# A change to a kernel

A Trainium2 kernel in raw Bass. Each change is traced through the code before it is run; then its result is given, and at the end why.

## The inputs

The reference program's inputs, by name, type and shape:

~~~text
x: float32 [128, 32, 128]
cond_1024: float32 [128, 128]
mask_BxSxSx11_ik0: int32 [128, 32, 32, 11]
L0_cond_W_self: float32 [128, 256]
L0_cond_b_self: float32 [128]
L0_cond_w_bias: float32 [11]
L0_cond_b_bias: float32 []
L0_cond_Wq: float32 [2, 128, 128]
L0_cond_bq: float32 [2, 128]
L0_cond_Wk: float32 [2, 128, 128]
L0_cond_bk: float32 [2, 128]
L0_cond_Wout: float32 [2, 16, 8, 128]
L0_cond_bout: float32 [2, 128]
L1_cond_Wqkv: float32 [128, 384]
L1_cond_Wproj: float32 [128, 128]
L1_cond_bproj: float32 [128]
L1_cond_W1: float32 [128, 512]
L1_cond_b1: float32 [512]
L1_cond_W2: float32 [512, 128]
L1_cond_b2: float32 [128]
L1_cond_g1: float32 [128]
L1_cond_be1: float32 [128]
L1_cond_g2: float32 [128]
L1_cond_be2: float32 [128]
L1_cond_Wada: float32 [128, 768]
L1_cond_bada: float32 [768]
L2_cond_ada_w: float32 [128, 768]
L2_cond_ada_b: float32 [768]
L2_cond_ssm_w1: float32 [128, 128]
L2_cond_ssm_b1: float32 [128]
L2_cond_ssm_w2: float32 [128, 128]
L2_cond_ssm_b2: float32 [128]
L2_cond_ff_w1: float32 [128, 256]
L2_cond_ff_b1: float32 [256]
L2_cond_ff_w2: float32 [256, 128]
L2_cond_ff_b2: float32 [128]
L3_cond_g1_w: float32 [128, 128]
L3_cond_g1_b: float32 [128]
L3_cond_b1_w: float32 [128, 128]
L3_cond_b1_b: float32 [128]
L3_cond_a1_w: float32 [128, 128]
L3_cond_a1_b: float32 [128]
L3_cond_g2_w: float32 [128, 128]
L3_cond_g2_b: float32 [128]
L3_cond_b2_w: float32 [128, 128]
L3_cond_b2_b: float32 [128]
L3_cond_a2_w: float32 [128, 128]
L3_cond_a2_b: float32 [128]
L3_cond_ln1_g: float32 [128]
L3_cond_ln1_b: float32 [128]
L3_cond_ln2_g: float32 [128]
L3_cond_ln2_b: float32 [128]
L3_cond_qkv_w: float32 [128, 384]
L3_cond_qkv_b: float32 [384]
L3_cond_proj_w: float32 [128, 128]
L3_cond_proj_b: float32 [128]
L3_cond_fc1_w: float32 [128, 512]
L3_cond_fc1_b: float32 [512]
L3_cond_fc2_w: float32 [512, 128]
L3_cond_fc2_b: float32 [128]
~~~

## The kernel

This version passes the check below. Parts that the changes do not touch are left out, as marked.

~~~python
from contextlib import ExitStack
import numpy as np
import concourse.bass as bass
from concourse import mybir
F32 = mybir.dt.float32
BF16 = mybir.dt.bfloat16
I32 = mybir.dt.int32
ALU = mybir.AluOpType
ACT = mybir.ActivationFunctionType
AX_X = mybir.AxisListType.X
P = 128
B, S, D = 128, 32, 128
L = 11
NONGT = 20
H, HD = 16, 8
GH = 4
NG = H // GH
STREAMS = 2
T = 4
BT = P // S
NB = T * BT
C = T * P
NIT = B * S // (C * STREAMS)
VW = HD + 1
# ... lines 25 to 27 left out
PAIRS = 2
BLOCKS = [
# ... lines 30 to 36 left out
NBLK = len(BLOCKS)
# ... lines 38 to 58 left out
        ("L3_cond_g2_w", 1), ("L3_cond_b2_w", 1), ("L3_cond_a2_w", 1)]
ATTN_OF_BLOCK = {0: 2, 4: 3}
NATT = 4
def list_fills():
# ... lines 63 to 71 stand in the diff
            a = ATTN_OF_BLOCK[j]
            names += [f"q a{a}", f"k a{a}", f"v a{a}", f"oA a{a}", f"oB a{a}", f"oT a{a}"]
        else:
            names += [f"h{j}.{u}" for u in range(hidden)]
        names += [f"y{j}", f"yT{j}"]
    return names
FILLS = list_fills()
NF = len(FILLS)
FILL = {name: n for n, name in enumerate(FILLS)}
# ... lines 81 to 125 stand in the diff
            return ctx.enter_context(nc.sbuf_tensor(name, shape, dt))
        def sem(name):
            return ctx.enter_context(nc.semaphore(name))
        def per_stream(make, name, *args):
            return [make(f"{name}_{s}", *args) for s in range(STREAMS)]
        ident = sb("ident", [P, P])
        ident16 = sb("ident16", [P, P], BF16)
# ... lines 133 to 143 left out
        causal = sb("causal", [P, S], BF16)
# ... lines 145 to 167 left out
        edge = per_stream(sb, "edge", [P, 2, T, S])
# ... lines 169 to 171 left out
        xn = per_stream(sb, "xn", [P, BT, D])
        xm0 = per_stream(sb, "xm0", [P, C])
        xm = per_stream(sb, "xm", [P, C])
        xT = xm0
        sfT = xm
# ... lines 177 to 182 left out
        qT = [per_stream(sb, f"qT{i}", [P, C]) for i in range(2)]
        kbd = [per_stream(sb, f"kbd{i}", [P, NB * GH * S]) for i in range(2)]
        v = [per_stream(sb, f"v{i}", [P, T, D]) for i in range(2)]
        vbd = [per_stream(sb, f"vbd{i}", [P, T * H, BT, VW]) for i in range(2)]
        prob_g = per_stream(sb, "prob_g", [P, NG, T * GH, S])
        prob = per_stream(sb, "prob", [P, NG, T * GH, S])
        probT = [[k[:].rearrange("p (g q n) -> p g q n", g=NG, n=S) for k in ks] for ks in kbd]
        adj_w = [q[:].rearrange("p g q m -> p (g q m)")[:, 0:T * S * L].rearrange("p (m l) -> p m l", l=L) for q in prob]
        mx = per_stream(sb, "mx", [P, NG, T * GH])
        recip = per_stream(sb, "recip", [P, 2, H // 2 * BT])
# ... lines 193 to 211 left out
        score = ctx.enter_context(nc.psum_tensor("score", [P, NG, NB * S], F32))
# ... lines 213 to 232 left out
        x_stored = per_stream(sem, "x_stored")
        filled = per_stream(sem, "filled")
# ... lines 235 to 237 left out
        q_ready = per_stream(sem, "q_ready")
        v_ready = per_stream(sem, "v_ready")
        kbd_ready = per_stream(sem, "kbd_ready")
        vbd_ready = per_stream(sem, "vbd_ready")
        exped = per_stream(sem, "exped")
# ... lines 243 to 250 left out
        biased = per_stream(sem, "biased")
        maxed = per_stream(sem, "maxed")
        shifted = per_stream(sem, "shifted")
        turned = per_stream(sem, "turned")
        recip_ready = per_stream(sem, "recip_ready")
# ... lines 256 to 261 stand in the diff
        veps_ready = per_stream(sem, "veps_ready")
        rstd_ready = per_stream(sem, "rstd_ready")
        xn_ready = per_stream(sem, "xn_ready")
        scaled = per_stream(sem, "scaled")
# ... lines 266 to 268 left out
        carrier = sem("carrier")
        scored = sem("scored")
        x_tok = t_in["x"].rearrange("(c t b) n f -> c t n b f", t=T, b=BT)
        out_tok = out.rearrange("(c t b) n f -> c t n b f", t=T, b=BT)
        adj_tok = t_in["mask_BxSxSx11_ik0"].rearrange("b n m l -> (b n) (m l)").rearrange(
            "(c t p) e -> c p t e", t=T, p=P)
        cond_tok = t_in["cond_1024"].rearrange("(c t b) f -> c t b f", t=T, b=BT)
        def vec(name, k=0):
            return cols[:, ROW[name] + k:ROW[name] + k + 1]
        def bank(s, name):
            return work[s][FILL[name] % 2]
        def count(it, per, k):
            return it[0] * per + (it[1] * per + k)
        def await_fill(eng, it, s, name):
            eng.wait_ge(filled[s], count(it, NF, FILL[name] + 1))
        def await_x(eng, it, s, k):
            eng.wait_ge(x_ready[s], count(it, NBLK + 1, k + 1))
        read_by = {"xT": (xT_ready, 1, 1), "qcT": (qcT_ready, 1, 1), "self": (sf_ready, 2, 2),
                   "self01": (out_step, 2, 1), "self23": (out_step, 2, 2)}
        for a_ in range(NATT):
# ... lines 289 to 291 left out
            read_by[f"oA a{a_}"] = (o_ready, 2 * NATT, 2 * a_ + 1)
            read_by[f"oB a{a_}"] = (o_ready, 2 * NATT, 2 * a_ + 2)
        for j_, a_ in ATTN_OF_BLOCK.items():
            read_by[f"oT a{a_}"] = (oT_ready, 2, a_ - 1)
        for j_ in range(NBLK):
            read_by[f"xn{j_}"] = (scaled, NBLK, j_ + 1)
            read_by[f"y{j_}"] = (y_ready, NBLK, j_ + 1)
            read_by[f"yT{j_}"] = (x_ready, NBLK + 1, j_ + 3)
            for u_ in range(BLOCKS[j_][2]):
                read_by[f"h{j_}.{u_}"] = (h_ready, NHID, HIDDEN_BEFORE[j_] + u_ + 1)
        def await_bank(eng, it, s, name):
            n = FILL[name]
            if n < 2:
                await_x(eng, it, s, 0)
# ... lines 306 to 327 stand in the diff
        def k_weight(a):
            return {0: wT[:, 4, :], 1: wT[:, 5, :], 2: w["L1_cond_Wqkv"][:, 0, D:2 * D],
                    3: w["L3_cond_qkv_w"][:, 0, D:2 * D]}[a]
        def v_weight(a):
            return {0: wT[:, 6, :], 1: wT[:, 7, :], 2: w["L1_cond_Wqkv"][:, 0, 2 * D:3 * D],
                    3: w["L3_cond_qkv_w"][:, 0, 2 * D:3 * D]}[a]
        def modw(j):
            layer, second = BLOCKS[j][1], j % 2
            if layer == 3:
                n = ("g2", "b2", "a2") if second else ("g1", "b1", "a1")
                return [wmod[f"L3_cond_{q}_w"] for q in n]
            m = wmod["L1_cond_Wada" if layer == 1 else "L2_cond_ada_w"]
            return [m[:, (3 * second + k) * D:(3 * second + k + 1) * D] for k in (1, 0, 2)]
        def modb(j):
            layer, second = BLOCKS[j][1], j % 2
# ... lines 343 to 353 left out
        DOWN = [None, "L1_cond_W2", "L2_cond_ssm_w2", "L2_cond_ff_w2", None, "L3_cond_fc2_w"]
        PROJ = {0: "L1_cond_Wproj", 4: "L3_cond_proj_w"}
        SETUP_BANKS = [work[0][0], work[0][1], work[1][0], work[1][1], score[:, 0], score[:, 1],
# ... lines 357 to 359 left out
        def _(sp):
            def load_inputs(c, s):
                for t in range(T):
                    sp.dma_start(x_in[s][S * t:S * t + S], x_tok[c, t]).then_inc(x_loaded[s], 16)
                for t in range(T):
                    src = cond_tok[c, t].unsqueeze(0).broadcast_to([S, BT, D])
                    sp.dma_start(q_in[s][S * t:S * t + S], src).then_inc(q_loaded[s], 16)
                sp.dma_start(adj[s][:].rearrange("p (t m) l -> p t (m l)", t=T), adj_tok[c]).then_inc(adj_loaded[s], 16)
            sp.dma_start(cond_in[:], t_in["cond_1024"]).then_inc(vec_loaded, 16)
            for name, k in VECTORS:
                src = t_in[name]
                if len(src.shape) == 2:
                    src = src.rearrange("a n -> (a n)")
                sp.dma_start(rows[ROW[name]:ROW[name] + k, :], src.rearrange("(k n) -> k n", k=k)).then_inc(vec_loaded, 16)
# ... lines 374 to 383 left out
            for s in range(STREAMS):
                sp.sem_inc(x_stored[s], 16 * T)
            def stage(it, kind, a, s):
                if kind == "stats" and a == 0:
                    await_x(sp, it, s, 1)
                    load_inputs((it[0] * STREAMS + STREAMS + s) % (NIT * STREAMS), s)
                if kind == "store":
                    await_x(sp, it, s, NBLK + 1)
# ... lines 392 to 398 stand in the diff
                sp.wait_ge(x_loaded[s], 16 * T * (NIT + 1))
                sp.wait_ge(q_loaded[s], 16 * T * (NIT + 1))
                sp.wait_ge(adj_loaded[s], 16 * (NIT + 1))
        @block.gpsimd
        def _(pool):
            pool.dma_start(wb[:], t_in["L0_cond_w_bias"].unsqueeze(0).broadcast_to([P, L])).then_inc(bcast_loaded, 16)
            pool.dma_start(bb[:], t_in["L0_cond_b_bias"].rearrange("(a b) -> a b", a=1).broadcast_to([P, 1])).then_inc(bcast_loaded, 16)
            pool.dma_start(bout[:].rearrange("p a f -> p (a f)"),
                           t_in["L0_cond_bout"].rearrange("a f -> (a f)").unsqueeze(0).broadcast_to([P, 2 * D])
# ... lines 408 to 416 left out
            for s in range(STREAMS):
                pool.memset(prob_g[s][:], 0.0).then_inc(const_step, 1)
# ... lines 419 to 423 left out
            pool.tensor_tensor(bout_sum[:], bout[:, 0], bout[:, 1], ALU.add).then_inc(const_step, 1)
            pool.wait_ge(sig_ready, 1)
            pool.tensor_tensor(siluT[:], condT[:], sig[:], ALU.mult).then_inc(silu_ready, 1)
            pool.wait_ge(const_step, 13)
            pool.wait_ge(mod_ready, NBLK + 1)
            def stage(it, kind, a, s):
                if kind == "graph_in":
                    pool.wait_ge(q_loaded[s], count(it, 16 * T, 16 * T))
                    pool.wait_ge(flag_ready[s], count(it, 1, 1))
                    pool.tensor_tensor(q_in[s][:], q_in[s][:], row_flag[s][:].unsqueeze(2).broadcast_to([P, BT, D]),
                                       ALU.mult).then_inc(qm_ready[s], 1)
                    await_x(pool, it, s, 0)
                    pool.sem_inc(carrier, 1)
                    mine = mod[:, :, bass.ds(it[0] * (STREAMS * NB) + (it[1] * STREAMS + s) * NB, NB)]
                    pool.tensor_copy(mod_t[s][:], mine).then_inc(modc_ready[s], 1)
                    pool.wait_ge(modc_ready[s], count(it, 2, 1))
# ... lines 440 to 455 stand in the diff
                    pool.wait_ge(veps_ready[s], count(it, NBLK, a + 1))
                    pool.tensor_tensor(rstd[s][:], veps[s][:], neg_half[:], ALU.pow).then_inc(rstd_ready[s], 1)
# ... lines 458 to 464 stand in the diff
            act.wait_ge(setup_filled, 1)
            act.activation(condT[:], SETUP_BANKS[0][:, 0:B], ACT.Copy).then_inc(cond_ready, 1)
            act.activation(sig[:], SETUP_BANKS[0][:, 0:B], ACT.Exp, scale=-1.0).then_inc(cond_ready, 1)
# ... lines 468 to 480 left out
            def stage(it, kind, a, s):
                if kind == "graph_in":
                    await_fill(act, it, s, "xT")
# ... lines 484 to 496 stand in the diff
                    width = NONGT if a < 2 else S
                    await_fill(act, it, s, f"k a{a}")
                    keys = bank(s, f"k a{a}")[:].rearrange("p (b m) -> p b m", m=S)[:, :, 0:width]
                    blocks = kbd[a % 2][s][:, 0:NB * GH * width].rearrange("p (b h m) -> p b h m", h=GH, m=width)
                    for h in range(GH):
# ... lines 502 to 518 stand in the diff
                    act.activation(oT[s][:], bank(s, f"oT a{att}")[:], ACT.Identity,
                                   bias=zero_col[:] if att == 2 else vec("L3_cond_qkv_b", 2)).then_inc(oT_ready[s], 1)
                if kind == "hidden":
                    for u in range(BLOCKS[a][2]):
                        await_fill(act, it, s, f"h{a}.{u}")
                        f = ACT.Gelu if BLOCKS[a][3] == "Gelu" else ACT.Gelu_apprx_tanh
                        act.activation(hT[s][u], bank(s, f"h{a}.{u}")[:], f, bias=vec(HID_BIAS[a], u)
                                       ).then_inc(h_ready[s], 1)
# ... lines 527 to 533 stand in the diff
            dve.wait_ge(const_step, 6)
            dve.tensor_copy(ident16[:], ident[:]).then_inc(ident16_ready, 1)
            dve.tensor_copy(col[:], col_i[:]).then_inc(masks_step, 1)
# ... lines 537 to 540 left out
            dve.tensor_tensor(quad[:], part[:, 0:S], part32[:], ALU.subtract).then_inc(masks_step, 1)
            head8 = col[:, 0:S].rearrange("p (h d) -> p h d", d=HD)[:, :, 0]
            dve.tensor_tensor(head_lo[:], part32[:, 0:GH], head8, ALU.subtract).then_inc(masks_step, 1)
            dve.wait_ge(masks_step, 5)
            dve.tensor_scalar(head_hi[:], head_lo[:], float(HD), None, ALU.is_lt).then_inc(masks_step, 1)
            dve.tensor_scalar(head_mask[:], head_lo[:], 0.0, None, ALU.is_ge).then_inc(masks_step, 1)
            dve.wait_ge(masks_step, 7)
            dve.tensor_tensor(head_mask[:], head_mask[:], head_hi[:], ALU.mult).then_inc(masks_step, 1)
# ... lines 549 to 552 left out
            dve.tensor_scalar(causal[:], later[:], CAUSAL, None, ALU.mult).then_inc(masks_step, 1)
            dve.wait_ge(cond_ready, 2)
            dve.tensor_scalar(sig[:], sig[:], 1.0, None, ALU.add).then_inc(cond_ready, 1)
            dve.wait_ge(cond_ready, 3)
            dve.reciprocal(sig[:], sig[:]).then_inc(sig_ready, 1)
# ... lines 558 to 560 left out
            dve.tensor_scalar(qb_col[:, 3:4], vec("L3_cond_qkv_b", 0), SCALE, None, ALU.mult).then_inc(masks_step, 1)
# ... lines 562 to 565 left out
            for j in range(NBLK):
                ps = SETUP_BANKS[3 + j]
# ... lines 568 to 578 left out
                if BLOCKS[j][1] < 3:
                    last = dve.tensor_scalar(gate, ps[:, 2 * B:3 * B], gt_b, None, ALU.add)
                else:
                    dve.wait_ge(alpha_ready, j - 3)
                    last = dve.tensor_scalar(gate, alpha[:, j - 4], 0.1, None, ALU.mult)
                if j in GAIN:
                    dve.tensor_scalar(scale, sc1[:, j], g, None, ALU.mult)
                    last = dve.scalar_tensor_tensor(out=shift, in0=sc1[:, j], scalar=be, in1=shift, op0=ALU.mult, op1=ALU.add)
                last.then_inc(mod_ready, 1)
            dve.memset(mod[:, :, B:B + NB], 0.0).then_inc(mod_ready, 1)
            for s in range(STREAMS):
                dve.memset(mx[s][:], 0.0).then_inc(x_ready[s], 1)
            def stage(it, kind, a, s):
                def chain(sem_, per, k):
                    dve.wait_ge(sem_, count(it, per, k))
                if kind == "graph_in":
                    dve.wait_ge(x_loaded[s], count(it, 16 * T, 16 * T))
                    dve.tensor_reduce(row_sum[s][:], x_in[s][:], AX_X, ALU.add).then_inc(rsum_ready[s], 1)
                    chain(rsum_ready[s], 1, 1)
                    dve.tensor_scalar(row_flag[s][:], row_sum[s][:], 0.0, None, ALU.not_equal).then_inc(flag_ready[s], 1)
                if kind == "edges":
                    dve.wait_ge(bcast_loaded, 16 * 3)
                    dve.wait_ge(adj_loaded[s], count(it, 16, 16))
                    dve.tensor_tensor(adj_w[s][:], adj[s][:], wb[:].unsqueeze(1).broadcast_to([P, T * S, L]),
                                      ALU.mult).then_inc(adjw_ready[s], 1)
                    dve.tensor_reduce(c_sum[s][:], adj[s][:], AX_X, ALU.add).then_inc(edge_step[s], 1)
                    dve.wait_ge(adjw_ready[s], count(it, 1, 1))
                    dve.tensor_reduce(u_sum[s][:], adj_w[s][:], AX_X, ALU.add).then_inc(edge_step[s], 1)
                    chain(edge_step[s], 4, 1)
                    dve.tensor_scalar(c_sum[s][:], c_sum[s][:], 0.0, NEG, ALU.is_gt, ALU.mult).then_inc(edge_step[s], 1)
                    chain(edge_step[s], 4, 2)
                    dve.tensor_scalar(u_sum[s][:], u_sum[s][:], bb[:], None, ALU.add).then_inc(edge_step[s], 1)
                    chain(edge_step[s], 4, 4)
                    dve.scalar_tensor_tensor(out=edge[s][:, 0].rearrange("p t m -> p (t m)"), in0=c_sum[s][:], scalar=-NEG,
                                             in1=u_sum[s][:], op0=ALU.add, op1=ALU.add).then_inc(edge_ready[s], 1)
                    chain(edge_ready[s], 2, 1)
# ... lines 615 to 679 stand in the diff
                if kind == "stats":
                    await_x(dve, it, s, a + 1)
                    for t in range(T):
                        dve.bn_stats(stats[s][:, t], x[s][:, t]).then_inc(stats_ready[s], 1)
                    chain(stats_ready[s], T * NBLK, T * a + T)
# ... lines 685 to 687 left out
                    chain(mv_ready[s], T * NBLK, T * a + T)
                    dve.tensor_scalar(veps[s][:], mv[s][:, :, 1], EPS[a], None, ALU.add).then_inc(veps_ready[s], 1)
                if kind == "norm":
                    dve.wait_ge(rstd_ready[s], count(it, NBLK, a + 1))
                    for t in range(T):
                        last = dve.tensor_scalar(xn[s][:, t], x[s][:, t], mv[s][:, t, 0:1], rstd[s][:, t:t + 1],
                                                 ALU.subtract, ALU.mult)
                        last.then_inc(xn_ready[s], 1)
                if kind == "modulate":
# ... lines 697 to 699 left out
                    await_fill(dve, it, s, f"xn{a}")
                    ps = bank(s, f"xn{a}")[:].rearrange("p (b n) -> p b n", n=S)
                    dve.tensor_tensor(xm0[s][:].rearrange("p (b n) -> p b n", n=S), ps,
                                      m[:, 3 * a].unsqueeze(2).broadcast_to([P, NB, S]), ALU.mult).then_inc(scaled[s], 1)
                    chain(scaled[s], NBLK, a + 1)
                    dve.tensor_tensor(xm[s][:].rearrange("p (b n) -> p b n", n=S), xm0[s][:].rearrange("p (b n) -> p b n", n=S),
                                      m[:, 3 * a + 1].unsqueeze(2).broadcast_to([P, NB, S]), ALU.add).then_inc(xm_ready[s], 1)
                if kind in ("project", "down"):
                    await_fill(dve, it, s, f"y{a}")
                    dve.scalar_tensor_tensor(out=yT[s].rearrange("p (b n) -> p b n", n=S),
                                             in0=bank(s, f"y{a}")[:].rearrange("p (b n) -> p b n", n=S),
                                             scalar=vec(OUT_BIAS[a]), in1=mod_b[s][:, 3 * a + 2].unsqueeze(2).broadcast_to([P, NB, S]),
                                             op0=ALU.add, op1=ALU.mult).then_inc(y_ready[s], 1)
                if kind == "residual":
                    await_fill(dve, it, s, f"yT{a}")
                    dve.tensor_tensor(x[s][:].rearrange("p t f -> p (t f)"), bank(s, f"yT{a}")[:],
                                      x[s][:].rearrange("p t f -> p (t f)"), ALU.add).then_inc(x_ready[s], 1)
# ... lines 717 to 723 stand in the diff
            pe.wait_ge(const_step, 6)
            pe.wait_ge(vec_loaded, 16 * (len(VECTORS) + 1))
            pe.transpose(SETUP_BANKS[0][:, 0:B], cond_in[:], ident[:])
            pe.transpose(SETUP_BANKS[0][:, B:B + NROWS], rows[:], ident[0:NROWS, 0:NROWS]).then_inc(setup_filled, 1)
            pe.wait_ge(raw_loaded, 16 * 4)
            for g in range(2):
                for k in range(4):
                    last = pe.transpose(SETUP_BANKS[1 + g][:, k * D:(k + 1) * D], raw[:, 4 * g + k], ident[:])
                last.then_inc(setup_filled, 1)
# ... lines 733 to 735 left out
            for j in range(NBLK):
                for k, wk in enumerate(modw(j)):
                    last = pe.matmul(SETUP_BANKS[3 + j][:, k * B:(k + 1) * B], wk, siluT[:] if BLOCKS[j][1] < 3 else condT[:],
                                     start=True, stop=True)
                last.then_inc(setup_filled, 1)
            pe.wait_ge(w_loaded, 16 * len(DIRECT))
            pe.wait_ge(wT_ready, 2)
            pe.wait_ge(ident16_ready, 1)
# ... lines 744 to 752 stand in the diff
                for b in range(n):
                    last = pe.transpose(bank(s, name)[:, b * D:(b + 1) * D], src[:, (first + b) * P:(first + b + 1) * P],
                                        ident[:])
                last.then_inc(filled[s], 1)
            def stage(it, kind, a, s):
                if kind == "graph_in":
                    pe.wait_ge(x_loaded[s], count(it, 16 * T, 16 * T))
                    await_bank(pe, it, s, "xT")
                    to_features(s, "xT", x_in[s], True)
# ... lines 762 to 832 stand in the diff
                    pe.wait_ge(o_ready[s], count(it, 2 * NATT, 2 * att + 2))
                    to_features(s, f"oT a{att}", o[0][s], False)
                if kind == "project":
                    att = ATTN_OF_BLOCK[a]
                    await_bank(pe, it, s, f"y{a}")
                    pe.wait_ge(oT_ready[s], count(it, 2, att - 1))
                    pe.matmul(bank(s, f"y{a}")[:], w[PROJ[a]][:, 0], oT[s][:], start=True, stop=True).then_inc(filled[s], 1)
                if kind == "hidden":
                    pe.wait_ge(xm_ready[s], count(it, NBLK, a + 1))
                    for u in range(BLOCKS[a][2]):
                        await_bank(pe, it, s, f"h{a}.{u}")
                        pe.matmul(bank(s, f"h{a}.{u}")[:], w[UP[a]][:, 0, u * D:(u + 1) * D], xm[s][:], start=True, stop=True
                                  ).then_inc(filled[s], 1)
                if kind == "down":
                    await_bank(pe, it, s, f"y{a}")
                    nh = BLOCKS[a][2]
                    for u in range(nh):
                        pe.wait_ge(h_ready[s], count(it, NHID, HIDDEN_BEFORE[a] + u + 1))
                        last = pe.matmul(bank(s, f"y{a}")[:], w[DOWN[a]][:, u], hT[s][u], start=(u == 0), stop=(u == nh - 1))
                    last.then_inc(filled[s], 1)
                if kind == "residual":
                    await_bank(pe, it, s, f"yT{a}")
                    pe.wait_ge(y_ready[s], count(it, NBLK, a + 1))
                    to_tokens(s, f"yT{a}", yT[s], 0, BT)
# ... lines 857 to 863 stand in the diff
    import concourse.bacc as _bacc
    from concourse import mybir as _mybir
    from concourse.bass_utils import run_bass_kernel_spmd as _run
    nc = _bacc.Bacc("TRN2", target_bir_lowering=False, num_devices=1)
    arrays, args = {}, {}
    for name, value in inputs.items():
# ... lines 870 to 874 left out
    out = nc.dram_tensor("out_x", (B, S, D), _mybir.dt.float32, kind="ExternalOutput").ap()
# ... lines 876 to 878 left out
~~~

## The check

Each version is built for the chip and then run in the instruction-level simulator with its race detector on. The run must end, and the outputs must be finite and agree with the reference within bounds. A version can fail by a data race, a semaphore race, a deadlock, NaN or inf, wrong values, a read of memory that it has not written, or a refusal by the build. The simulator fills memory that was never written with NaN and refuses most reads of bytes that still belong to an earlier tile.

## Change 1, to the kernel above

~~~diff
--- before.py
+++ after.py
@@ -63,9 +63,7 @@
     names = ["xT", "qcT", "self"]
     for d in range(2):
         names += [f"q a{d}", f"k a{d}", f"v a{d}"]
-    for d in range(2):
-        names += [f"oA a{d}", f"oB a{d}"]
-    names += ["self01", "self23"]
+    names += ["oA a0", "oB a0", "self01", "self23", "oA a1", "oB a1"]
     for j, (kind, _, hidden, _) in enumerate(BLOCKS):
         names.append(f"xn{j}")
         if kind == "attn":
@@ -81,45 +79,52 @@
 assert NF % 2 == 0
 HIDDEN_BEFORE = [sum(b[2] for b in BLOCKS[:j]) for j in range(NBLK + 1)]
 NHID = HIDDEN_BEFORE[-1]
+def by_pair(kind, a):
+    return [(kind, a * PAIRS + pair) for pair in range(PAIRS)]
 def list_stages():
-    stages = [("graph_in", 0), ("edges", 0)]
-    stages += [("qkv", 0), ("qkv", 1), ("scores", 0), ("softmax", 0), ("scores", 1), ("turn", 0), ("values", 0),
-               ("softmax", 1), ("turn", 1), ("values", 1)]
-    stages.append(("graph_out", 0))
+    stages = [("graph_in", 0), ("self", 0), ("edges", 0)]
+    stages += [("keys", 0), ("values_in", 0), ("keys", 1), ("values_in", 1), *by_pair("scores", 0),
+               *by_pair("softmax", 0), *by_pair("scores", 1), *by_pair("turn", 0), *by_pair("values", 0),
+               ("self_out", 0), *by_pair("softmax", 1), *by_pair("turn", 1), *by_pair("values", 1), ("graph_out", 0)]
     for j, (kind, *_rest) in enumerate(BLOCKS):
         stages += [("stats", j), ("norm", j), ("modulate", j)]
         if kind == "attn":
             a = ATTN_OF_BLOCK[j]
-            stages += [("qkv", a), ("scores", a), ("softmax", a), ("turn", a), ("values", a),
-                       ("gather", j), ("project", j)]
+            stages += [("keys", a), ("values_in", a), *by_pair("scores", a), *by_pair("softmax", a),
+                       *by_pair("turn", a), *by_pair("values", a), ("gather", j), ("project", j)]
         else:
             stages += [("hidden", j), ("down", j)]
         stages.append(("residual", j))
     stages.append(("store", 0))
     return stages
 STAGES = list_stages()
-HEAD = 5
-LAG = 7
-def order():
+HEAD = 4
+MERGE = {
+    "tensor": ("000000000000101010101010101010101010101010101010101010101010101010101010101010101010101010"
+               "10101010101010101010101010101010101010101010101010101010101010111111111111"),
+    "vector": ("000000000000101010101010101010101010101010101010101010101010101010101010101010101010101010"
+               "10101010101010101010101010101010101010101010101010101010101010111111111111"),
+    "scalar": ("000000000000101010101010101010101010101010101010101010101010101010101010101010101010101010"
+               "10101010101010101010101010101010101010101010101010101010101010111111111111"),
+    "gpsimd": ("000000000000101010101010101010101010101010101010101010101010101010101010101010101010101010"
+               "10101010101010101010101010101010101010101010101010101010101010111111111111"),
+}
+MERGE["sync"] = MERGE["vector"]
+def order(merge):
     first = [(*st, 0, 0) for st in STAGES[HEAD:]] + [(*st, 0, 1) for st in STAGES[:HEAD]]
     second = [(*st, 1, 0) for st in STAGES]
-    out = []
-    for n in range(len(STAGES) + LAG):
-        if n < len(STAGES):
-            out.append(first[n])
-        if n >= LAG:
-            out.append(second[n - LAG])
-    return out
+    streams = [iter(first), iter(second)]
+    assert merge.count("0") == merge.count("1") == len(STAGES)
+    return [next(streams[int(s)]) for s in merge]
 PROLOGUE = [(*st, 0, 0) for st in STAGES[:HEAD]]
-ORDER = order()
+ORDERS = {engine: order(merge) for engine, merge in MERGE.items()}
 def score_uses(stages):
-    return [(a, s, ahead) for kind, a, s, ahead in stages if kind == "scores"]
-USES = score_uses(ORDER)
-SLOT = {(a, s): (n, ahead) for n, (a, s, ahead) in enumerate(USES)}
+    return [(q, s, ahead) for kind, q, s, ahead in stages if kind == "scores"]
+USES = score_uses(ORDERS["tensor"])
+SLOT = {(q, s): (n, ahead) for n, (q, s, ahead) in enumerate(USES)}
 NSLOT = len(USES)
 EARLY = len(score_uses(PROLOGUE))
-assert not EARLY or USES[-1][1:] == (0, 1)
-assert USES[-1][0] == NATT - 1 or EARLY
+assert all(use[1:] == (0, 1) for use in USES[NSLOT - EARLY:])
 def build(nc, t_in, out):
     with ExitStack() as ctx:
         def sb(name, shape, dt=F32):
@@ -256,6 +261,7 @@
         o_ready = per_stream(sem, "o_ready")
         osum_step = per_stream(sem, "osum_step")
         out_step = per_stream(sem, "out_step")
+        gsum_ready = per_stream(sem, "gsum_ready")
         x_ready = per_stream(sem, "x_ready")
         stats_ready = per_stream(sem, "stats_ready")
         mv_ready = per_stream(sem, "mv_ready")
@@ -306,22 +312,25 @@
             else:
                 signal, per, k = read_by[FILLS[n - 2]]
                 eng.wait_ge(signal[s], count(it, per, k))
-        def await_score_bank(eng, it, a, s, pair):
-            n, ahead = SLOT[a, s]
-            pa, ps, before = USES[n - 1]
-            if it[1] < ahead and n == NSLOT - EARLY:
+        def await_score_bank(eng, it, q, s):
+            n, ahead = SLOT[q, s]
+            same = [m for m in range(NSLOT) if USES[m][0] % PAIRS == q % PAIRS]
+            m = same[same.index(n) - 1]
+            wraps = m >= n
+            pq, ps, before = USES[m]
+            if it[1] < ahead and wraps | (m < NSLOT - EARLY):
                 return
-            if n == 0 and not before:
+            if wraps and not before:
                 await_x(eng, it, ps, 0)
                 return
-            it = (it[0], it[1] - ahead + before - (n == 0))
-            if pa < 2:
-                eng.wait_ge(biased[ps], count(it, 2 * PAIRS, pa * PAIRS + pair + 1))
+            it = (it[0], it[1] - ahead + before - wraps)
+            if pq < 2 * PAIRS:
+                eng.wait_ge(biased[ps], count(it, 2 * PAIRS, pq + 1))
             else:
-                eng.wait_ge(shifted[ps], count(it, NATT * PAIRS, pa * PAIRS + pair + 1))
-        def await_pair(eng, it, a, s, pair):
-            n, ahead = SLOT[a, s]
-            eng.wait_ge(scored, count((it[0], it[1] - ahead), NSLOT * PAIRS, (EARLY + n) * PAIRS + pair + 1))
+                eng.wait_ge(shifted[ps], count(it, NATT * PAIRS, pq + 1))
+        def await_scores(eng, it, q, s):
+            n, ahead = SLOT[q, s]
+            eng.wait_ge(scored, count((it[0], it[1] - ahead), NSLOT, EARLY + n + 1))
         def q_weight(a):
             return {0: wT[:, 2, :], 1: wT[:, 3, :], 2: w["L1_cond_Wqkv"][:, 0, 0:D],
                     3: w["L3_cond_qkv_w"][:, 0, 0:D]}[a]
@@ -392,7 +401,7 @@
                     for t in range(T):
                         sp.dma_start(out_tok[it[0] * STREAMS + s, t], x[s][S * t:S * t + S]).then_inc(x_stored[s], 16)
             with sp.Fori(0, NIT) as it:
-                for kind, a, s, ahead in ORDER:
+                for kind, a, s, ahead in ORDERS["sync"]:
                     stage((it, ahead), kind, a, s)
             for s in range(STREAMS):
                 sp.wait_ge(x_stored[s], 16 * T * (NIT + 1))
@@ -440,16 +449,14 @@
                     pool.sem_inc(carrier, 1)
                     pool.tensor_copy(mod_b[s][:].rearrange("p j (b t) -> p j b t", b=BT),
                                      mod_t[s][:].rearrange("p j (t b) -> p j b t", b=BT)).then_inc(modc_ready[s], 1)
-                if kind == "qkv":
+                if kind == "values_in":
                     pool.wait_ge(v_ready[s], count(it, NATT, a + 1))
                     pool.tensor_tensor(vbd[a % 2][s][:, :, :, 0:HD],
                                        v[a % 2][s][:].rearrange("p t (h d) -> p (t h) d", d=HD).unsqueeze(2).broadcast_to([P, T * H, BT, HD]),
                                        seq_mask[:].unsqueeze(1).unsqueeze(3).broadcast_to([P, T * H, BT, HD]),
                                        ALU.mult).then_inc(vbd_ready[s], 1)
-                if kind == "graph_out":
-                    pool.wait_ge(o_ready[s], count(it, 2 * NATT, 4))
-                    pool.tensor_tensor(o[0][s][:], o[0][s][:], o[1][s][:], ALU.add).then_inc(osum_step[s], 1)
-                    pool.wait_ge(osum_step[s], count(it, 2, 1))
+                if kind == "self_out":
+                    pool.wait_ge(o_ready[s], count(it, 2 * NATT, 2))
                     pool.tensor_tensor(o[0][s][:], o[0][s][:], bout_sum[:].unsqueeze(1).broadcast_to([P, BT, D]),
                                        ALU.add).then_inc(osum_step[s], 1)
                 if kind == "stats":
@@ -458,7 +465,7 @@
             for kind, a, s, ahead in PROLOGUE:
                 stage((0, ahead), kind, a, s)
             with pool.Fori(0, NIT) as it:
-                for kind, a, s, ahead in ORDER:
+                for kind, a, s, ahead in ORDERS["gpsimd"]:
                     stage((it, ahead), kind, a, s)
         @block.scalar
         def _(act):
@@ -484,13 +491,14 @@
                     act.activation(xT[s][:], bank(s, "xT")[:], ACT.Copy).then_inc(xT_ready[s], 1)
                     await_fill(act, it, s, "qcT")
                     act.activation(qcT[s][:], bank(s, "qcT")[:], ACT.Copy).then_inc(qcT_ready[s], 1)
+                if kind == "self":
                     await_fill(act, it, s, "self")
                     act.activation(sfT[s][:], bank(s, "self")[:], ACT.Identity, bias=vec("L0_cond_b_self")
                                    ).then_inc(sf_ready[s], 1)
                     act.activation(sfP[s][:].rearrange("p (b t n) -> p b t n", b=BT, t=T),
                                    bank(s, "self")[:].rearrange("p (t b n) -> p b t n", b=BT, t=T),
                                    ACT.Identity, bias=vec("L0_cond_b_self")).then_inc(sf_ready[s], 1)
-                if kind == "qkv":
+                if kind == "keys":
                     await_fill(act, it, s, f"q a{a}")
                     act.activation(qT[a % 2][s][:], bank(s, f"q a{a}")[:], ACT.Identity, scale=SCALE, bias=qb_col[:, a:a + 1]
                                    ).then_inc(q_ready[s], 1)
@@ -502,17 +510,18 @@
                         last = act.activation(blocks[:, :, h], keys, ACT.Identity, scale=head_mask[:, h:h + 1],
                                               bias=kb_head[:, a, h:h + 1])
                     last.then_inc(kbd_ready[s], 1)
+                if kind == "values_in":
                     await_fill(act, it, s, f"v a{a}")
                     act.activation(v[a % 2][s][:].rearrange("p t f -> p (t f)"), bank(s, f"v a{a}")[:], ACT.Copy
                                    ).then_inc(v_ready[s], 1)
                 if kind == "softmax":
-                    for pair in range(PAIRS):
-                        act.wait_ge(shifted[s], count(it, NATT * PAIRS, a * PAIRS + pair + 1))
-                        if a < 2:
-                            e = prob_g[s][:, 2 * pair:2 * pair + 2, :, 0:NONGT].rearrange("p g q m -> p (g q) m")
-                        else:
-                            e = prob[s][:, 2 * pair:2 * pair + 2]
-                        act.activation(e, e, ACT.Exp).then_inc(exped[s], 1)
+                    pair = a % PAIRS
+                    act.wait_ge(shifted[s], count(it, NATT * PAIRS, a + 1))
+                    if a < 2 * PAIRS:
+                        e = prob_g[s][:, 2 * pair:2 * pair + 2, :, 0:NONGT].rearrange("p g q m -> p (g q) m")
+                    else:
+                        e = prob[s][:, 2 * pair:2 * pair + 2]
+                    act.activation(e, e, ACT.Exp).then_inc(exped[s], 1)
                 if kind == "gather":
                     att = ATTN_OF_BLOCK[a]
                     await_fill(act, it, s, f"oT a{att}")
@@ -527,7 +536,7 @@
             for kind, a, s, ahead in PROLOGUE:
                 stage((0, ahead), kind, a, s)
             with act.Fori(0, NIT) as it:
-                for kind, a, s, ahead in ORDER:
+                for kind, a, s, ahead in ORDERS["scalar"]:
                     stage((it, ahead), kind, a, s)
         @block.vector
         def _(dve):
@@ -615,65 +624,61 @@
                     dve.transpose(edge[s][:, 1].rearrange("p t m -> p (t m)"), edge[s][:, 0].rearrange("p t m -> p (t m)")
                                   ).then_inc(edge_ready[s], 1)
                 if kind == "softmax":
-                    step = a * PAIRS
-                    n = NATT * PAIRS
-                    if a < 2:
-                        pg = prob_g[s]
+                    pair, graph = a % PAIRS, a < 2 * PAIRS
+                    groups = slice(2 * pair, 2 * pair + 2)
+                    await_scores(dve, it, a, s)
+                    if graph:
                         if a == 0:
                             chain(edge_ready[s], 2, 2)
-                        src = [pg[:, 2 * q:2 * q + 2, :, 0:NONGT].rearrange("p g q m -> p (g q) m") for q in range(PAIRS)]
-                        dst = src
+                        for g in (2 * pair, 2 * pair + 1):
+                            last = dve.tensor_tensor(
+                                prob_g[s][:, g, :, 0:NONGT].rearrange("p (t h) m -> p t h m", t=T),
+                                score[:, g, 0:T * GH * NONGT].rearrange("p (t h m) -> p t h m", t=T, m=NONGT),
+                                edge[s][:, a // PAIRS, :, 0:NONGT].unsqueeze(2).broadcast_to([P, T, GH, NONGT]), ALU.add)
+                        last.then_inc(biased[s], 1)
+                        chain(biased[s], 2 * PAIRS, a + 1)
+                        src = dst = prob_g[s][:, groups, :, 0:NONGT].rearrange("p g q m -> p (g q) m")
                     else:
-                        src = [score[:, 2 * q:2 * q + 2].rearrange("p g (q m) -> p (g q) m", m=S) for q in range(PAIRS)]
-                        dst = [prob[s][:, 2 * q:2 * q + 2].rearrange("p g q m -> p (g q) m") for q in range(PAIRS)]
-                    width = NONGT if a < 2 else S
-                    for pair in range(PAIRS):
-                        await_pair(dve, it, a, s, pair)
-                        if a < 2:
-                            for g in (2 * pair, 2 * pair + 1):
-                                last = dve.tensor_tensor(
-                                    pg[:, g, :, 0:NONGT].rearrange("p (t h) m -> p t h m", t=T),
-                                    score[:, g, 0:T * GH * NONGT].rearrange("p (t h m) -> p t h m", t=T, m=NONGT),
-                                    edge[s][:, a, :, 0:NONGT].unsqueeze(2).broadcast_to([P, T, GH, NONGT]), ALU.add)
-                            last.then_inc(biased[s], 1)
-                            chain(biased[s], 2 * PAIRS, PAIRS * a + pair + 1)
-                        dve.tensor_reduce(mx[s][:, 2 * pair:2 * pair + 2].rearrange("p g q -> p (g q)"), src[pair], AX_X,
-                                          ALU.max).then_inc(maxed[s], 1)
-                        chain(maxed[s], n, step + pair + 1)
-                        m = mx[s][:, 2 * pair:2 * pair + 2].rearrange("p g q -> p (g q)").unsqueeze(2)
-                        dve.tensor_tensor(dst[pair], src[pair], m.broadcast_to([P, 2 * NB, width]), ALU.subtract
-                                          ).then_inc(shifted[s], 1)
+                        src = score[:, groups].rearrange("p g (q m) -> p (g q) m", m=S)
+                        dst = prob[s][:, groups].rearrange("p g q m -> p (g q) m")
+                    m = mx[s][:, groups].rearrange("p g q -> p (g q)")
+                    dve.tensor_reduce(m, src, AX_X, ALU.max).then_inc(maxed[s], 1)
+                    chain(maxed[s], NATT * PAIRS, a + 1)
+                    dve.tensor_tensor(dst, src, m.unsqueeze(2).broadcast_to([P, 2 * NB, NONGT if graph else S]),
+                                      ALU.subtract).then_inc(shifted[s], 1)
                 if kind == "turn":
-                    step = a * PAIRS
-                    n = NATT * PAIRS
-                    pr = prob_g[s] if a < 2 else prob[s]
-                    for pair in range(PAIRS):
-                        dve.wait_ge(exped[s], count(it, n, step + pair + 1))
-                        dve.transpose(probT[a % 2][s][:, 2 * pair:2 * pair + 2].rearrange("p g q n -> p (g q n)"),
-                                      pr[:, 2 * pair:2 * pair + 2].rearrange("p g q n -> p (g q n)")
-                                      ).then_inc(turned[s], 1)
+                    att, pair = divmod(a, PAIRS)
+                    groups = slice(2 * pair, 2 * pair + 2)
+                    pr = prob_g[s] if att < 2 else prob[s]
+                    dve.wait_ge(exped[s], count(it, NATT * PAIRS, a + 1))
+                    dve.transpose(probT[att % 2][s][:, groups].rearrange("p g q n -> p (g q n)"),
+                                  pr[:, groups].rearrange("p g q n -> p (g q n)")).then_inc(turned[s], 1)
                 if kind == "values":
-                    dst = o[a] if a < 2 else o[0]
+                    att, i = divmod(a, PAIRS)
+                    name = f"o{'AB'[i]} a{att}"
+                    dst = o[att] if att < 2 else o[0]
                     hh = H // 2
-                    halves = [bank(s, f"o{c} a{a}")[:, 0:hh * BT * VW].rearrange("p (h b c) -> p h b c", b=BT, c=VW)
-                              for c in "AB"]
-                    for i, c in enumerate("AB"):
-                        await_fill(dve, it, s, f"o{c} a{a}")
-                        dve.reciprocal(recip[s][:, i].rearrange("p (h b) -> p h b", b=BT), halves[i][:, :, :, HD]
-                                       ).then_inc(recip_ready[s], 1)
-                        chain(recip_ready[s], 2 * NATT, 2 * a + i + 1)
-                        dve.tensor_tensor(dst[s][:, :, hh * HD * i:hh * HD * (i + 1)].rearrange("p b (h d) -> p h b d", d=HD),
-                                          halves[i][:, :, :, 0:HD],
-                                          recip[s][:, i].rearrange("p (h b) -> p h b", b=BT).unsqueeze(3).broadcast_to([P, hh, BT, HD]),
-                                          ALU.mult).then_inc(o_ready[s], 1)
-                if kind == "graph_out":
-                    dve.wait_ge(osum_step[s], count(it, 2, 2))
-                    dve.wait_ge(x_stored[s], count(it, 16 * T, 16 * T))
+                    half = bank(s, name)[:, 0:hh * BT * VW].rearrange("p (h b c) -> p h b c", b=BT, c=VW)
+                    await_fill(dve, it, s, name)
+                    dve.reciprocal(recip[s][:, i].rearrange("p (h b) -> p h b", b=BT), half[:, :, :, HD]
+                                   ).then_inc(recip_ready[s], 1)
+                    chain(recip_ready[s], 2 * NATT, a + 1)
+                    dve.tensor_tensor(dst[s][:, :, hh * HD * i:hh * HD * (i + 1)].rearrange("p b (h d) -> p h b d", d=HD),
+                                      half[:, :, :, 0:HD],
+                                      recip[s][:, i].rearrange("p (h b) -> p h b", b=BT).unsqueeze(3).broadcast_to([P, hh, BT, HD]),
+                                      ALU.mult).then_inc(o_ready[s], 1)
+                if kind == "self_out":
+                    dve.wait_ge(osum_step[s], count(it, 1, 1))
                     for i, name in enumerate(("self01", "self23")):
                         await_fill(dve, it, s, name)
-                        dve.tensor_tensor(o[1][s][:, 2 * i:2 * i + 2], bank(s, name)[:, 0:2 * D].rearrange("p (t f) -> p t f", f=D),
+                        dve.tensor_tensor(o[0][s][:, 2 * i:2 * i + 2], bank(s, name)[:, 0:2 * D].rearrange("p (t f) -> p t f", f=D),
                                           o[0][s][:, 2 * i:2 * i + 2], ALU.add).then_inc(out_step[s], 1)
+                if kind == "graph_out":
                     chain(out_step[s], 2, 2)
+                    chain(o_ready[s], 2 * NATT, 4)
+                    dve.tensor_tensor(o[1][s][:], o[0][s][:], o[1][s][:], ALU.add).then_inc(gsum_ready[s], 1)
+                    chain(gsum_ready[s], 1, 1)
+                    dve.wait_ge(x_stored[s], count(it, 16 * T, 16 * T))
                     dve.scalar_tensor_tensor(out=x[s][:].rearrange("p t f -> p (t f)"), in0=o[1][s][:].rearrange("p t f -> p (t f)"),
                                              scalar=0.0, in1=x_in[s][:].rearrange("p t f -> p (t f)"), op0=ALU.max,
                                              op1=ALU.add).then_inc(x_ready[s], 1)
@@ -717,7 +722,7 @@
             for kind, a, s, ahead in PROLOGUE:
                 stage((0, ahead), kind, a, s)
             with dve.Fori(0, NIT) as it:
-                for kind, a, s, ahead in ORDER:
+                for kind, a, s, ahead in ORDERS["vector"]:
                     stage((it, ahead), kind, a, s)
         @block.tensor
         def _(pe):
@@ -744,9 +749,10 @@
             pe.wait_ge(masks_step, 14)
             pe.wait_ge(mod_ready, NBLK + 1)
             pe.wait_ge(const_step, 13)
-            def to_features(s, name, src, by_tiles):
+            def to_features(s, name, src, by_tiles, await_seq=lambda b: None):
                 ps = bank(s, name)[:].rearrange("p (t b n) -> p b t n" if by_tiles else "p (b t n) -> p b t n", t=T, n=S)
                 for b in range(BT):
+                    await_seq(b)
                     last = pe.transpose(ps[:, b], src[:, b], ident[:])
                 last.then_inc(filled[s], 1)
             def to_tokens(s, name, src, first, n):
@@ -762,71 +768,73 @@
                     await_bank(pe, it, s, "qcT")
                     pe.wait_ge(qm_ready[s], count(it, 1, 1))
                     to_features(s, "qcT", q_in[s], True)
+                if kind == "self":
                     await_bank(pe, it, s, "self")
                     pe.wait_ge(xT_ready[s], count(it, 1, 1))
                     pe.matmul(bank(s, "self")[:], wT[:, 0], xT[s][:], start=True, stop=False)
                     pe.wait_ge(qcT_ready[s], count(it, 1, 1))
                     pe.matmul(bank(s, "self")[:], wT[:, 1], qcT[s][:], start=False, stop=True).then_inc(filled[s], 1)
-                if kind == "qkv":
+                src = sfT[s] if a < 2 else xm[s]
+                if kind == "keys":
                     if a < 2:
                         pe.wait_ge(sf_ready[s], count(it, 2, 1))
                     else:
                         pe.wait_ge(xm_ready[s], count(it, NBLK, 1 if a == 2 else 5))
-                    src = sfT[s] if a < 2 else xm[s]
                     await_bank(pe, it, s, f"q a{a}")
                     pe.matmul(bank(s, f"q a{a}")[:], q_weight(a), src[:], start=True, stop=True).then_inc(filled[s], 1)
                     await_bank(pe, it, s, f"k a{a}")
                     pe.matmul(bank(s, f"k a{a}")[:], k_weight(a), src[:], start=True, stop=True).then_inc(filled[s], 1)
+                if kind == "values_in":
                     await_bank(pe, it, s, f"v a{a}")
                     for t in range(T):
                         last = pe.matmul(bank(s, f"v a{a}")[:, t * D:(t + 1) * D], src[:, t * P:(t + 1) * P], v_weight(a),
                                          start=True, stop=True)
                     last.then_inc(filled[s], 1)
                 if kind == "scores":
-                    width = NONGT if a < 2 else S
-                    pe.wait_ge(q_ready[s], count(it, NATT, a + 1))
-                    pe.wait_ge(kbd_ready[s], count(it, NATT, a + 1))
-                    for pair in range(PAIRS):
-                        await_score_bank(pe, it, a, s, pair)
-                        for g in (2 * pair, 2 * pair + 1):
-                            if a == 2:
-                                pe.matmul(score[:, g], ident16[:], causal[:].unsqueeze(1).broadcast_to([P, NB, S]),
-                                          start=True, stop=False, skip_group_check=True)
-                        pe.sem_inc(carrier, 1)
-                        cw = GH * width
+                    att, pair = divmod(a, PAIRS)
+                    cw = GH * (NONGT if att < 2 else S)
+                    if pair == 0:
+                        pe.wait_ge(q_ready[s], count(it, NATT, att + 1))
+                        pe.wait_ge(kbd_ready[s], count(it, NATT, att + 1))
+                    await_score_bank(pe, it, a, s)
+                    for g in (2 * pair, 2 * pair + 1):
+                        if att == 2:
+                            pe.matmul(score[:, g], ident16[:], causal[:].unsqueeze(1).broadcast_to([P, NB, S]),
+                                      start=True, stop=False, skip_group_check=True)
+                    pe.sem_inc(carrier, 1)
+                    for t in range(T):
+                        for b in range(BT):
+                            q = t * BT + b
+                            for g in (2 * pair, 2 * pair + 1):
+                                last = pe.matmul(score[S * b:S * b + S, g, t * cw:(t + 1) * cw],
+                                                 qT[att % 2][s][32 * g:32 * g + 32, q * S:(q + 1) * S],
+                                                 kbd[att % 2][s][32 * g:32 * g + 32, q * cw:(q + 1) * cw],
+                                                 start=(att != 2), stop=True, skip_group_check=(att == 2),
+                                                 tile_position=(32 * g, S * b))
+                    last.then_inc(scored, 1)
+                if kind == "values":
+                    att, pair = divmod(a, PAIRS)
+                    name = f"o{'AB'[pair]} a{att}"
+                    pe.wait_ge(vbd_ready[s], count(it, NATT, att + 1))
+                    await_bank(pe, it, s, name)
+                    pe.wait_ge(turned[s], count(it, NATT * PAIRS, a + 1))
+                    for h in range(2 * GH):
+                        g, hg = 2 * pair + h // GH, h % GH
                         for t in range(T):
-                            for b in range(BT):
-                                q = t * BT + b
-                                for g in (2 * pair, 2 * pair + 1):
-                                    last = pe.matmul(score[S * b:S * b + S, g, t * cw:(t + 1) * cw],
-                                                     qT[a % 2][s][32 * g:32 * g + 32, q * S:(q + 1) * S],
-                                                     kbd[a % 2][s][32 * g:32 * g + 32, q * cw:(q + 1) * cw],
-                                                     start=(a != 2), stop=True, skip_group_check=(a == 2),
-                                                     tile_position=(32 * g, S * b))
-                        last.then_inc(scored, 1)
-                if kind == "values":
-                    pe.wait_ge(vbd_ready[s], count(it, NATT, a + 1))
-                    for pair, c in enumerate("AB"):
-                        await_bank(pe, it, s, f"o{c} a{a}")
-                        pe.wait_ge(turned[s], count(it, NATT * PAIRS, a * PAIRS + pair + 1))
-                        ps = bank(s, f"o{c} a{a}")
-                        for h in range(2 * GH):
-                            g, hg = 2 * pair + h // GH, h % GH
-                            for t in range(T):
-                                last = pe.matmul(ps[S * t:S * t + S, h * BT * VW:(h + 1) * BT * VW],
-                                                 probT[a % 2][s][:, g, t * GH + hg],
-                                                 vbd[a % 2][s][:, t * H + 2 * GH * pair + h].rearrange("p b c -> p (b c)"),
-                                                 start=True, stop=True)
-                        last.then_inc(filled[s], 1)
-                if kind == "graph_out":
+                            last = pe.matmul(bank(s, name)[S * t:S * t + S, h * BT * VW:(h + 1) * BT * VW],
+                                             probT[att % 2][s][:, g, t * GH + hg],
+                                             vbd[att % 2][s][:, t * H + 2 * GH * pair + h].rearrange("p b c -> p (b c)"),
+                                             start=True, stop=True)
+                    last.then_inc(filled[s], 1)
+                if kind == "self_out":
                     for i, name in enumerate(("self01", "self23")):
                         await_bank(pe, it, s, name)
                         pe.wait_ge(sf_ready[s], count(it, 2, 2))
                         to_tokens(s, name, sfP[s], 2 * i, 2)
                 if kind == "norm":
                     await_bank(pe, it, s, f"xn{a}")
-                    pe.wait_ge(xn_ready[s], count(it, T * NBLK, T * a + T))
-                    to_features(s, f"xn{a}", xn[s], BLOCKS[a][0] == "attn")
+                    to_features(s, f"xn{a}", xn[s], BLOCKS[a][0] == "attn",
+                                lambda b: pe.wait_ge(xn_ready[s], count(it, T * NBLK, T * a + b + 1)))
                 if kind == "gather":
                     att = ATTN_OF_BLOCK[a]
                     await_bank(pe, it, s, f"oT a{att}")
@@ -857,7 +865,7 @@
             for kind, a, s, ahead in PROLOGUE:
                 stage((0, ahead), kind, a, s)
             with pe.Fori(0, NIT) as it:
-                for kind, a, s, ahead in ORDER:
+                for kind, a, s, ahead in ORDERS["tensor"]:
                     stage((it, ahead), kind, a, s)
 def kernel(**inputs):
     import numpy as _np
~~~

### Trace

1. The diff in its order.
- `list_fills`: `self01`, `self23` move between the att 0 and att 1 outputs; this changes parity of `work[s]` banks.
- `by_pair`, `list_stages`: attention stages are split by pair, and `qkv` becomes `keys` and `values_in`; `self`, `self_out` are new.
- `HEAD = 4`, `MERGE`, `order(merge)`, `ORDERS`: new interleaving of the streams on each engine.
- `USES`, `SLOT`, `NSLOT`, `EARLY`: now per pair.
- `gsum_ready`: new semaphore per stream.
- `await_score_bank`, `await_scores`: new waits on `biased`, `shifted`, `scored` for the four PSUM banks of `score`.
- gpsimd: bias sum moves to `self_out`, touching `o[0]`; `osum_step` goes to one increment.
- scalar: stage names and one exp per pair.
- vector: softmax, turn, values per pair; `self_out` writes `o[0]`; `graph_out` writes `o[1]`, then `x`.
- tensor: per-pair scores and values; `norm` waits `xn_ready` per tile.

2. Fill order. Tensor per stream issues `xT qcT`, `self`, `q k v` of a0 then a1, `oA a0 oB a0`, `self01 self23`, `oA a1 oB a1`. The new name list is the same sequence, so `FILL[name] + 1` matches the value of `filled`. Fill n waits for the reader of n-2: `oA a1` (13) waits for `self01` (11) through `(out_step, 2, 1)`, which vector increments in `self_out`, before `values` 2. This closes.

3. Output sum. Values 0 and 1 raise `o_ready` to 2; gpsimd waits for 2, adds `bout_sum` to `o[0]`, raises `osum_step` to 1. Vector waits `count(it, 1, 1)` = 1, matching the single remaining increment. It then writes `o[0]`, waits `out_step` 2 and `o_ready` 4, writes `o[1]`, waits `gsum_ready` 1, and reads `o[1]`. Each same-engine read after write has a wait, which the Trainium skill's VectorE page asks for. Closed.

4. `probT` shares `kbd`. Could turn of pair 0 overwrite keys that pair 1 scores still read? Vector runs `softmax` 0 and 1, each with `await_scores`, before `turn` 0, so both score groups have finished. Closed.

5. Stage indices for one stream: 0 graph_in, 1 self, 2 edges, 3 keys0, 4 values_in0, 5 keys1, 6 values_in1, 7-8 scores 0,1, 9-10 softmax 0,1, 11-12 scores 2,3, 13-14 turn, 15-16 values, 17 self_out, 18-19 softmax 2,3, 20-21 turn, 22-23 values, 24 graph_out, 25 stats, 26 norm, 27 modulate, 28 keys2, 29 values_in2, 30-31 scores 4,5, 32-33 softmax 4,5. The four MLP blocks have 6 stages and the two attention blocks 16, so the total is 25 + 32 + 24 + 1 = 82. The merge string has 12 zeros, 70 times `10`, and 12 ones: 164 characters, 82 of each. The assertion holds.

6. Merge positions. `first` starts at stage 4 of stream 0. The twelve zeros take stages 4 to 15. Then stream 1 stage 0, stream 0 stage 16, and so on: stream 1 stage m comes just after stream 0 stage 15 + m. Every engine has this same string. `EARLY` is 0, since the prologue has no scores; the assertion over the empty slice holds. `NSLOT` is 16.

7. `USES` in tensor order: (0,s0) (1,s0) (2,s0) (3,s0), then stream 1 stages 7, 8, 11, 12 fall after stream 0 stages 22, 23, 26, 27: (0,s1) (1,s1) (2,s1) (3,s1). Next comes stream 0 stage 30, which is (4,s0), slot 8.

8. First trips of the bank wait. (2,s0) waits `biased[0]` >= 1 from softmax 0 at stage 9, which is earlier: fine. (0,s1) waits for (2,s0), `biased[0]` >= 3 from stage 18, earlier than 22: fine. (2,s1) waits `biased[1]` >= 1 from stream 1 stage 9, after stream 0 stage 24: fine.

9. Does (4,s0) have its release in time? n = 8; even slots before it are 0, 2, 4, 6, so m = 6, the use (2,s1). `wraps` is false, pq = 2 < 4, so tensor executes `eng.wait_ge(biased[ps], count(it, 2 * PAIRS, pq + 1))`: `biased[1]` >= 3 in iteration 0. The increments of `biased[1]` come from stream 1 softmax 0 (1), softmax 1 (2), softmax 2 (3). Softmax 2 is stream 1 stage 18, which stands after stream 0 stage 33 on vector.

10. What stands in front of it on vector? Stream 0 stage 32, softmax 4, begins with `await_scores(dve, it, a, s)`: `scored` >= 0 + 8 + 1 = 9. Tensor has made 8 increments and the ninth belongs to the `last` matmul of (4,s0), behind the wait of step 9. Vector's block is in order, so it cannot skip to stream 1 softmax 2.
 Cycle: tensor at (4,s0) needs `biased[1]` = 3 (it is 2); vector needs `scored` = 9 (it is 8).

11. Can another increment meet either wait? `scored` is incremented only by tensor's scores stages. `biased[1]` is incremented only in the printed graph branch of softmax, by vector for stream 1. Neither depends on timing. Work before these points can proceed: stream 1 stages 9 and 10 fall after stream 0 stages 24 and 25, with `scored` already raised to 5 and 6.

12. Against the old order: there stream 0's third attention scores came between stream 1's two graph scores, and the release came from stream 1 softmax 0, which vector met before stream 0's softmax. The longer lead of stream 0 puts both graph uses of stream 1 in front, and so makes the release its second graph softmax, while that softmax falls too late.

13. Remaining places. Per-tile `xn_ready` waits are T*a + b + 1, matching one increment per tile. `gsum_ready` counts one per trip. `exped` and `turned` use a + 1 of 8 per trip. No other fault appears in these. The bank-wait cycle occurs in iteration 0 on every schedule, before any output is stored, so the forecast is a deadlock between the tensor and vector queues.

Verdict before the run: it deadlocks (chance of passing: 4 in 100).

### Result

The version deadlocked.

~~~text
DeadlockException: Deadlock detected!
simulate(): machine quiescent with 16 timeline(s) still parked — deadlock:
  Core 0: DVE waits for PE, PE waits for DVE.
  The program has branches, so an instruction said to be still to come may never run.
  Core 0: DVE is stuck at I-1058 (Reciprocal, kernel.py:663): filled_1 (Sem126) is 9 and must be >= 10. PE I-189
~~~

## Trying a fix

Step 9 found it: (4,s0) holds tensor. The `Reciprocal` waits in stream 1 `values` 0, stage 15, for fill 10, `oA a0`, queued behind (4,s0); vector stops there, before step 10's place. The message is cut after PE I-189. The repair must put stream 1 softmax 2 before (4,s0).

~~~diff
--- before.py
+++ after.py
@@ -101,12 +101,8 @@
 HEAD = 4
 MERGE = {
-    "tensor": ("000000000000101010101010101010101010101010101010101010101010101010101010101010101010101010"
-               "10101010101010101010101010101010101010101010101010101010101010111111111111"),
-    "vector": ("000000000000101010101010101010101010101010101010101010101010101010101010101010101010101010"
-               "10101010101010101010101010101010101010101010101010101010101010111111111111"),
-    "scalar": ("000000000000101010101010101010101010101010101010101010101010101010101010101010101010101010"
-               "10101010101010101010101010101010101010101010101010101010101010111111111111"),
-    "gpsimd": ("000000000000101010101010101010101010101010101010101010101010101010101010101010101010101010"
-               "10101010101010101010101010101010101010101010101010101010101010111111111111"),
+    "tensor": "0" * 8 + "10" * 74 + "1" * 8,
+    "vector": "0" * 8 + "10" * 74 + "1" * 8,
+    "scalar": "0" * 8 + "10" * 74 + "1" * 8,
+    "gpsimd": "0" * 8 + "10" * 74 + "1" * 8,
 }
 MERGE["sync"] = MERGE["vector"]
~~~

Each string keeps 82 of each digit, and stream 1 stage m now follows stream 0 stage 11 + m. Stream 1 softmax 2 and 3 precede (4,s0) and (5,s0); stream 0 softmax 2 and 3 precede (0,s1) and (1,s1). The slot order and the counts stay. Seven or nine leading zeros would break one side, so the margin is narrow. A race in the new sums or a fault in left-out lines could still show, but none is visible. Chance of passing: 90 in 100.

The patched version passed the check.

The run confirms that the four new orders end and pass; the patched version was not run on a chip. It cures the cycle and gives up four stages of stream 0's lead. "Seven or nine leading zeros would break one side" is false: vector has no work between wait and release there. With nine, stream 1 softmax 2 stands just after (4,s0) and still releases it, so the cause's "must" is too strong.

## Why change 1 failed

Each engine runs its list in order, so a wait must be met by work that needs nothing queued behind that wait on the waiting engine; this comes from the code. Before the change the release stood behind the blocked scores stage too, but vector reached it with nothing in between that needed tensor. Here stream 1 stages 15 to 17 come between, and each needs a fill queued behind that wait. A chip would hang too: the Trainium skill's page on debugging hangs names unsatisfiable semaphore waits as a cause.

The trace in hindsight. The forecast was right. Steps 6 to 9 decided it: the offset of 15, slot 8 with slot 6 before it, and the release from stream 1 stage 18 all recount.

Step 10 is false in "vector needs `scored` = 9": vector stops earlier, at stream 1 stage 15, which follows stream 0 stage 30, and stage 32 is never reached. Step 11 is false in "Work before these points can proceed": stream 1 `("values", 0)` stands before stage 32 on vector and cannot proceed. The cycle's tensor half is right, its vector half is the wrong wait. Step 1 is false in "this changes parity of `work[s]` banks": `self01` goes from fill 13 to 11, `self23` from 14 to 12, `oA a1` from 11 to 13 and `oB a1` from 12 to 14, so each keeps its bank. Step 12 is false in "The longer lead of stream 0": stream 1 `graph_in` stood after stream 0 `graph_out` before the change and stands after stream 0 `("values", 0)` now, so the lead is shorter, and that puts both graph uses of stream 1 in front. The patched version passed, so no second fault was hidden from the check.

To carry over. When a change to the interleaving of two streams alters their offset, find for each shared-bank wait the stage that releases it, then walk the releasing engine's list from the start up to that release for the first wait that needs, directly or through another engine, work behind the blocked stage.
